# A change to a kernel

A Trainium2 kernel in raw Bass. Each change is traced through the code before it is run; then its result is given, and at the end why.

## The inputs

From the reference program:

~~~python
kernel_name = 'mk_gps_d1_gnn_r8_2ac593'
~~~

The reference program's inputs, by name, type and shape:

~~~text
x: float32 [1250, 512]
src: int32 [21250]
dst: int32 [21250]
L0_gnn_W1: float32 [512, 512]
L0_gnn_b1: float32 [512]
L0_gnn_W2: float32 [512, 512]
L0_gnn_b2: float32 [512]
L0_mix_Wq: float32 [512, 512]
L0_mix_Wkv: float32 [1024, 512]
L0_ffn_ln_scale: float32 [512]
L0_ffn_ln_bias: float32 [512]
L0_ffn_shared_in_w: float32 [2048, 512]
L0_ffn_shared_out_w: float32 [512, 1024]
L0_ffn_shared_out_b: float32 [512]
L0_ffn_expert_in_w: float32 [2048, 512]
L0_ffn_expert_out_weight: float32 [8, 512, 1024]
L0_ffn_expert_out_bias: float32 [8, 512]
L0_ffn_group_gate_w: float32 [2, 512]
L0_ffn_expert_gate_w: float32 [8, 512]
L0_ffn_group_bias: float32 [2]
L0_ffn_expert_bias: float32 [8]
~~~

## The kernel

This version passes the check below. Parts that the changes do not touch are left out, as marked.

~~~python
from contextlib import ExitStack
import numpy as np
import concourse.bass as bass
from concourse import mybir
F32 = mybir.dt.float32
F16 = mybir.dt.float16
I32 = mybir.dt.int32
U32 = mybir.dt.uint32
ALU = mybir.AluOpType
ACT = mybir.ActivationFunctionType
AX = mybir.AxisListType
N_NODES, D, HEADS, HID = 1250, 512, 8, 1024
N_EDGES = 21250
P = 125
T = N_NODES // P
KB = D // 128
HB = HID // 128
EXPERTS, GROUPS, PER_GROUP = 8, 2, 4
GATES = GROUPS + EXPERTS
CHUNKS = N_EDGES // P
HALF = CHUNKS // 2
COLS = [(0, 417), (417, 417), (834, 416)]
WIDE = 3 * 417
UNIT = 2048
MAX_TILES = (2 * N_NODES + EXPERTS * 127) // 128
# ... lines 26 to 35 stand in the diff
S_G = 2.0 ** -4
S_H = 2.0 ** 4
LN_EPS = 1e-5
ATT_EPS = 1e-6
IN_RANGE = "the tables of the chunk search stay within the chunks"
CO_SHIFT = 4096
class Region:
    def __init__(self, nc, start, size):
        self.nc, self.at, self.end = nc, start, start + size
    def put(self, name, shape, dt):
        size = int(np.prod(shape[1:])) * (2 if dt == F16 else 4)
        t = self.nc.alloc_sbuf_tensor_at(name, list(shape), dt, offset=self.at, align_bytes=4)
        self.at += (size + 3) // 4 * 4
        assert self.at <= self.end, (name, self.at, self.end)
        return t
def gps_layer(nc, d, out, hid_dram):
    with ExitStack() as ctx:
        base = (nc.sbuf_base + 31) // 32 * 32
# ... lines 54 to 56 left out
        def slots(first, n=1):
            return region(base + first * slot_bytes, n * slot_bytes)
        top = base + 16 * slot_bytes
        r_x = region(top, T * D * 4)
        r_stage = region(r_x.end, 2 * UNIT * 4)
        r_f = region(r_stage.end, T * D * 4)
        r_g = region(r_f.end, 20000)
        small = region(r_g.end, nc.sbuf_usable_end - r_g.end)
        wslots = slots(0, 16).put("wslots", [128, 16, 2, UNIT], F16)
        x_sb = r_x.put("x_sb", [P, T, D], F32)
        stage = r_stage.put("stage", [128, 2, UNIT], F32)
        def again(r):
            return region(r.end - size_of[r], size_of[r])
        size_of = {r_f: T * D * 4, r_g: 20000}
        xn = r_f.put("xn", [P, 2, T, D], F16)
        xnT = r_g.put("xnT", [128, 2, KB, N_NODES], F16)
# ... lines 73 to 83 stand in the diff
        dsti = r.put("dsti", [P, CHUNKS], I32)
        srcf = r.put("srcf", [P, CHUNKS + 2], F32)
        dstf = r.put("dstf", [P, CHUNKS + 2], F32)
        dst2 = r.put("dst2", [HALF, 2, P], I32)
        diag = r.put("diag", [HALF, 4, HALF], F16)
        mnmx = r.put("mnmx", [HALF, 4], F32)
        rngf = r.put("rngf", [T, 4, CHUNKS], F32)
        cup = r.put("cup", [T, 2, CHUNKS], F32)
# ... lines 92 to 107 stand in the diff
        rbuf = region(*spare).put("rbuf", [128, 2, 417], F32)
        adjT = region(r_q.end - 424, 3 * slot_bytes + 424).put("adjT", [P, T, N_NODES], F16)
        fT = again(r_f).put("fT", [128, 2, KB, N_NODES], F16)
        r = again(r_g)
        z2 = r.put("z2", [P, 2, D], F32)
        ft = r.put("ft", [128, 2, KB, P], F32)
        hot_p = r.put("hot_p", [P, 2 * T, 128], F16)
        hot_j = r.put("hot_j", [P, 2 * T, 4, JW], F16)
        lg = r.put("lg", [P, T, GATES], F32)
        identf = r.put("identf", [128, 128], F32)
        r = region(*spare)
        cntT = r.put("cntT", [EXPERTS + 1, N_NODES], F16)
        mask16 = r.put("mask16", [P, T, EXPERTS], F16)
# ... lines 121 to 141 stand in the diff
        y = r.put("y", [128, 2, D], F32)
        pad0 = r.put("pad0", [128, D], F32)
        heT = again(r_g).put("heT", [128, 2, 2, HB, 128], F16)
        ident = small.put("ident", [128, 128], F16)
        tri = small.put("tri", [128, 128], F16)
        ones = small.put("ones", [128, 128], F16)
        onesf = small.put("onesf", [128, 2], F32)
        b1 = small.put("b1", [128, KB], F32)
        b1s = small.put("b1s", [128, KB], F32)
        lnp = small.put("lnp", [128, 2, KB], F32)
        lns = small.put("lns", [128, 2, KB], F32)
        gw = small.put("gw", [128, KB, GATES], F32)
        gb = small.put("gb", [P, GATES], F32)
# ... lines 155 to 158 left out
        ve = small.put("ve", [P, 2, 1], F32)
        sd = small.put("sd", [P, 2, 1], F32)
# ... lines 161 to 165 left out
        bias9 = small.put("bias9", [EXPERTS + 1, 2, D], F16)
# ... lines 167 to 172 left out
        ps = ctx.enter_context(nc.psum_tensor("ps", [128, 8, 512], F32))
        ps16 = ps[:, :, :].bitcast(F16)
        def sem(name):
            return ctx.enter_context(nc.semaphore(name))
        edge_in, x_in, small_in, stage_in = sem("edge_in"), sem("x_in"), sem("small_in"), sem("stage_in")
        b2_in, hid_out, acc_out, pad_out = sem("b2_in"), sem("hid_out"), sem("acc_out"), sem("pad_out")
        const_ok, const2_ok = sem("const_ok"), sem("const2_ok")
        w_hi, w_lo = sem("w_hi"), sem("w_lo")
# ... lines 181 to 187 left out
        ln_bn, ln_mv, ln_ve, ln_sd, ln_r, z_ok = (
            sem("ln_bn"), sem("ln_mv"), sem("ln_ve"), sem("ln_sd"), sem("ln_r"), sem("z_ok"))
# ... lines 190 to 198 left out
        f1_ps, g_act, g_lo = sem("f1_ps"), sem("g_act"), sem("g_lo")
        w2_ps, x1_done, zt_ps, ft_act, f_hi, f_lo, gate_ps, lg_done = (
            sem("w2_ps"), sem("x1_done"), sem("zt_ps"), sem("ft_act"), sem("f_hi"), sem("f_lo"),
            sem("gate_ps"), sem("lg_done"))
        ei_ps, ei_sil, ei_mul, ei_hi, ei_lo = (
            sem("ei_ps"), sem("ei_sil"), sem("ei_mul"), sem("ei_hi"), sem("ei_lo"))
# ... lines 205 to 218 left out
        def tiles(eng, step, peeled=1):
            for i in range(peeled):
                step(i)
            with eng.Fori(peeled, T // 2) as i:
                step(i)
        def later(i, b, n=1):
            return not isinstance(i, int) or 2 * i + b >= n
        @block.sync
        def _(sp):
# ... lines 228 to 231 left out
            sp.dma_start(x_sb[0:112, :, :], xv[0:112]).then_inc(x_in, 16)
            sp.dma_start(x_sb[112:P, :, :], xv[112:P]).then_inc(x_in, 16)
# ... lines 234 to 237 left out
            sp.dma_start(gw[:, :, :], d["gate_w"]).then_inc(small_in, 16)
            sp.dma_start(gb[:, :], d["gate_b"].broadcast_to((P, GATES))).then_inc(small_in, 16)
            sp.dma_start(bias_in[0:EXPERTS, :], d["expert_b"]).then_inc(small_in, 16)
            sp.dma_start(bias_in[EXPERTS:EXPERTS + 1, :], d["shared_b"]).then_inc(small_in, 16)
# ... lines 242 to 250 left out
        def _(pool):
# ... lines 252 to 254 left out
            pool.affine_select(out=ident[:, :], in_=ident[:, :], compare_op=ALU.not_equal, fill=1.0,
                               base=0, pattern=[[-1, 128]], channel_multiplier=1).then_inc(const_ok, 1)
            pool.affine_select(out=tri[:, :], in_=ones[:, :], compare_op=ALU.is_gt, fill=0.0,
                               base=0, pattern=[[1, 128]], channel_multiplier=-1).then_inc(const_ok, 1)
            exact = {"allow_small_or_imprecise_dtypes": True}
            pool.iota(cup[:, 0, :], [[1, CHUNKS]], base=1, channel_multiplier=0, **exact).then_inc(const_ok, 1)
            pool.iota(cup[:, 1, :], [[-1, CHUNKS]], base=CHUNKS, channel_multiplier=0, **exact).then_inc(const_ok, 1)
            pool.iota(even[:, :], [[2, HALF]], base=0, channel_multiplier=0, **exact).then_inc(const_ok, 1)
            pool.iota(tlo[:, :], [[P, 2]], base=0, channel_multiplier=P, **exact).then_inc(const_ok, 1)
            pool.iota(iota[:, :], [[1, WIDE + 1]], base=0, channel_multiplier=0, **exact).then_inc(const_ok, 1)
            pool.iota(node_id[:, :], [[P, T]], base=0, channel_multiplier=1, **exact).then_inc(const_ok, 1)
            pool.memset(onesf[:, :], 1.0).then_inc(const_ok, 1)
            pool.iota(pad_row[:, :], [[1, 1]], base=N_NODES, channel_multiplier=1, **exact).then_inc(const_ok, 1)
            pool.memset(srcf[:, CHUNKS:], -1.0).then_inc(const_ok, 1)
            pool.memset(dstf[:, CHUNKS:], -1.0).then_inc(const_ok, 1)
            def ln_low(i):
                for b in range(2):
# ... lines 272 to 274 left out
                    pool.tensor_tensor(xn[:, 1, t, :], z1[:, b, :], xn[:, 0, t, :], ALU.subtract)\
                        .then_inc(xn_lo, 1)
            tiles(pool, ln_low)
            pool.wait_ge(b2_in, 16)
            def add_att(i):
                for b in range(2):
                    t = 2 * i + b
                    pool.tensor_tensor(x_sb[:, t, :], x_sb[:, t, :], b2b[:, :], ALU.add).then_inc(att_added, 1)
                    pool.wait_ge(att_added, 2 * t + 1)
                    pool.wait_ge(o_done, t + 1)
                    pool.sem_inc(passed, 1)
# ... lines 286 to 294 stand in the diff
                        n = 2 * (2 * i + b) + j
                        pool.wait_ge(ei_hi, n + 1)
# ... lines 297 to 302 stand in the diff
                        n = 3 * m2 + c
                        pool.wait_ge(si_hi, 6 * u + n + 1)
                        pool.tensor_tensor(hsl[:, 2 * u + m2, at:at + w], h32_s[:, n % 2, 0:w],
                                           hsh[:, 2 * u + m2, at:at + w], ALU.subtract).then_inc(si_lo, 1)
            pool.wait_ge(slots_ok, 1)
            with pool.Fori(0, 4) as u:
# ... lines 309 to 311 left out
            pool.wait_ge(hid_out, 16 * T)
            pool.wait_ge(slots_ok, 1)
            def fetch(i, b):
                j = 2 * i + b
                pool.tensor_copy(gcur[:, b:b + 1], gidx[:, bass.ds(j, 1)]).then_inc(idx_ok, 1)
                pool.wait_ge(idx_ok, j + 1)
                pool.sem_inc(passed, 1)
                pool.indirect_dma_start(
                    out=got[:, b, :], out_offset=None, in_=hid_dram[:, :],
                    in_offset=bass.IndirectOffsetOnAxis(ap=gcur[:, b:b + 1], axis=0)).then_inc(got_ok[b], 16)
            def put(i, b):
                j = 2 * i + b
                pool.tensor_copy(scur[:, b:b + 1], sidx[:, bass.ds(j, 1)]).then_inc(idx2_ok, 1)
                pool.wait_ge(idx2_ok, j + 1)
                pool.wait_ge(y_ok, j + 1)
                if later(i, b):
                    pool.wait_ge(added, 16 * j)
                pool.sem_inc(passed, 1)
                pool.indirect_dma_start(
                    out=out[:, :], out_offset=bass.IndirectOffsetOnAxis(ap=scur[:, b:b + 1], axis=0),
                    in_=y[:, b, :], in_offset=None, compute_op=ALU.add).then_inc(added, 16)
# ... lines 333 to 350 left out
        def _(act):
            def split_hi(u, slot, half=None):
                half = u % 2 if half is None else half
                act.wait_ge(stage_in, 16 * (u + 1))
                act.activation(wslots[:, slot, 0, :], stage[:, half, :], ACT.Copy, scale=S_W).then_inc(w_hi, 1)
            act.wait_ge(edge_in, 48)
            act.activation(dstf[:, 0:CHUNKS], dsti[:, :], ACT.Copy).then_inc(edges_f, 1)
            act.activation(srcf[:, 0:CHUNKS], srci[:, :], ACT.Copy).then_inc(edges_f, 1)
            act.wait_ge(small_in, n_small)
            act.activation(bias9[:, 0, :], bias_in[:, :], ACT.Copy, scale=S_W).then_inc(bias_hi, 1)
            act.activation(b1s[:, :], b1[:, :], ACT.Copy, scale=S_G).then_inc(par_ok, 1)
            act.activation(lns[:, :, :], lnp[:, :, :], ACT.Copy, scale=S_F).then_inc(par_ok, 1)
            def turn_out(t):
# ... lines 364 to 366 left out
                act.activation(o, v, ACT.Copy).then_inc(adj_out, 1)
            act.wait_ge(tab_ok, 1)
            split_hi(U_WK, SLOT_WK)
            def count_rows(i):
                for b in range(2):
                    t = 2 * i + b
                    act.wait_ge(ln_ve, t + 1)
                    act.activation(sd[:, b, :], ve[:, b, :], ACT.Sqrt).then_inc(ln_sd, 1)
# ... lines 375 to 379 left out
                    act.activation(a_row[:, b, 0:WIDE].rearrange("p (c w) -> p c w", c=3),
                                   ps[0:P, 3 * b:3 * b + 3, 0:417], ACT.Copy).then_inc(a_copied, 1)
# ... lines 382 to 384 left out
                    act.activation(xn[:, 0, t, :], z1[:, b, :], ACT.Copy).then_inc(xn_hi, 1)
# ... lines 386 to 393 left out
            def xcol(t):
                act.wait_ge(xcol_ps, t + 1)
                act.activation(xnT[:, :, :, bass.ds(t * P, P)],
                               ps[:, 6:8, 0:4 * P].rearrange("p a (k n) -> p a k n", k=KB),
                               ACT.Copy).then_inc(xcol_out, 1)
            act.wait_ge(bias_lo, 1)
            xcol(0)
            def keys(i, last=False):
                for b in range(2):
# ... lines 403 to 409 left out
                    act.activation(ebuf[0:P, b, :], ps[0:P, 2 * b, :], ACT.Relu,
                                   scale=-1 / (S_X * S_W)).then_inc(k_neg, 1)
                    act.activation(kbuf[:, b, :], ps[0:P, 2 * b, :], ACT.Relu, scale=1 / (S_X * S_W))
                    act.wait_ge(k_neg, t + 1)
                    act.activation(ebuf[0:P, b, :], ebuf[0:P, b, :], ACT.Exp, scale=-1.0).then_inc(k_act, 1)
# ... lines 415 to 419 left out
            def queries(i):
                for m2 in range(2):
                    for c, (at, w) in enumerate(COLS):
# ... lines 423 to 427 left out
                        act.activation(ebuf[:, n % 2, 0:w], ps[:, bank, 0:w], ACT.Relu,
                                       scale=-1 / (S_X * S_W)).then_inc(q_neg, 1)
                        act.activation(qT[:, 2 * i + m2, at:at + w], ps[:, bank, 0:w], ACT.Relu,
                                       scale=1 / (S_X * S_W))
                        act.wait_ge(q_neg, 6 * i + n + 1)
                        act.activation(ebuf[:, n % 2, 0:w], ebuf[:, n % 2, 0:w], ACT.Exp,
                                       scale=-1.0).then_inc(q_act, 1)
# ... lines 435 to 437 left out
            act.dma_start(b2b[:, :], d["b2"].broadcast_to((P, D))).then_inc(b2_in, 16)
            def sums(i):
                for m2 in range(2):
                    act.wait_ge(n_ps, 2 * i + m2 + 1)
                    for c, (at, w) in enumerate(COLS):
                        bank = [4, 5, 6, 7, 0, 1][3 * m2 + c]
                        act.activation(h1T[:, 0, 2 * i + m2, at:at + w], ps[:, bank, 0:w], ACT.Copy,
                                       scale=S_G / S_X).then_inc(n_hi, 1)
# ... lines 446 to 449 left out
            for u in range(4):
                split_hi(U_SIN + u, SLOT_SIN + u)
            act.wait_ge(par_ok, 2)
            def hidden(i):
                for m2 in range(2):
                    m = 2 * i + m2
                    for c, (at, w) in enumerate(COLS):
                        n = 3 * m2 + c
                        act.wait_ge(f1_ps, 6 * i + n + 1)
                        if not isinstance(i, int) or i or n >= 2:
                            act.wait_ge(g_lo, 6 * i + n - 1)
                        act.activation(rbuf[:, n % 2, 0:w], ps[:, 2 + n, 0:w], ACT.Relu,
                                       scale=1 / S_W, bias=b1s[:, m:m + 1])
                        act.activation(r1T[:, 0, m, at:at + w], ps[:, 2 + n, 0:w], ACT.Relu,
                                       scale=1 / S_W, bias=b1s[:, m:m + 1]).then_inc(g_act, 1)
            hidden(0)
# ... lines 466 to 516 stand in the diff
            act.wait_ge(slots_ok, 1)
            act.wait_ge(eid_ok, 1)
            def sin(u, first):
                split_hi(U_EXP + 2 + u, 2 + u)
                for m2 in range(2):
                    for c, (at, w) in enumerate(COLS):
# ... lines 523 to 526 left out
                        act.activation(sil_s[:, n % 2, 0:w], ps[:, 2 * c, 0:w], ACT.Silu,
                                       scale=1 / (S_F * S_W)).then_inc(si_sil, 1)
                        act.wait_ge(si_mul, 6 * u + n + 1)
                        act.activation(hsh[:, 2 * u + m2, at:at + w], h32_s[:, n % 2, 0:w], ACT.Copy)\
                            .then_inc(si_hi, 1)
            sin(0, True)
            with act.Fori(1, 4) as u:
                sin(u, False)
            act.wait_ge(cnt_ps, 1)
            for g, n in ((0, 4), (1, 4), (2, 2)):
                act.activation(cntT[0:EXPERTS, g * 500:g * 500 + n * P], ps[0:EXPERTS, [6, 7, 0][g], 0:n * P],
# ... lines 538 to 545 stand in the diff
                    act.wait_ge(so_done, t + 1)
                    act.dma_start(out[bass.ds(t * P, P), :], acc[:, b, :]).then_inc(acc_out, 16)
            with act.Fori(0, T // 2) as i:
                sout(i)
            act.wait_ge(acc_out, 16 * T)
            def turned_hi(i, b):
                j = 2 * i + b
                act.wait_ge(tr_ps, j + 1)
                if later(i, b, 2):
                    act.wait_ge(ex_ps, j - 1)
                act.activation(heT[:, b, 0, :, :], ps16[:, 4 + 2 * b, :].rearrange("p (h n) -> p h n", h=HB),
                               ACT.Copy).then_inc(ht_hi, 1)
            def weighted(i, b):
                j = 2 * i + b
                act.wait_ge(ex_ps, j + 1)
                if later(i, b, 2):
                    act.wait_ge(added, 16 * (j - 1))
                act.activation(y[:, b, :], ps[:, b, :], ACT.Copy, scale=wsl[:, bass.ds(j, 1)]).then_inc(y_ok, 1)
            def routed(i, units):
                for b in range(2):
                    turned_hi(i, 1) if b == 0 else turned_hi(i + 1, 0)
                    if units:
                        split_hi(2 * i + (U_LATE + b), 2 * i + (SLOT_LATE + b), (U_LATE + b) % 2)
# ... lines 569 to 571 left out
            with act.Fori(1, LATE // 2) as i:
                routed(i, True)
            with act.Fori(LATE // 2, MAX_TILES // 2) as i:
# ... lines 575 to 577 left out
        def _(dve):
# ... lines 579 to 583 left out
            def split_lo(u, slot, half=None):
                half = u % 2 if half is None else half
                dve.wait_ge(w_hi, u + 1)
                dve.scalar_tensor_tensor(out=wslots[:, slot, 1, :], in0=stage[:, half, :], scalar=S_W,
                                         in1=wslots[:, slot, 0, :], op0=ALU.mult, op1=ALU.subtract)\
                   .then_inc(w_lo, 1)
            def stats(n, b, src, scale, add):
# ... lines 591 to 596 left out
                dve.tensor_scalar(ve[:, b, :], mv[:, b, 1:2], scale, add, ALU.mult, ALU.add).then_inc(ln_ve, 1)
            def normalise(n, b, src, dst, scale):
                dve.wait_ge(ln_sd, n + 1)
                dve.reciprocal(rst[:, b, 0:1], sd[:, b, :]).then_inc(ln_r, 1)
                dve.wait_ge(ln_r, 4 * n + 1)
                dve.tensor_scalar(rst[:, b, 1:2], ve[:, b, :], rst[:, b, 0:1], rst[:, b, 0:1],
                                  ALU.mult, ALU.mult).then_inc(ln_r, 1)
                dve.wait_ge(ln_r, 4 * n + 2)
                dve.tensor_scalar(rst[:, b, 2:3], rst[:, b, 1:2], -0.5, 1.5, ALU.mult, ALU.add).then_inc(ln_r, 1)
                dve.wait_ge(ln_r, 4 * n + 3)
                dve.tensor_scalar(rst[:, b, 3:4], rst[:, b, 2:3], rst[:, b, 0:1], scale,
                                  ALU.mult, ALU.mult).then_inc(ln_r, 1)
                dve.wait_ge(ln_r, 4 * n + 4)
                dve.tensor_scalar(dst, src, mv[:, b, 0:1], rst[:, b, 3:4],
                                  ALU.subtract, ALU.mult).then_inc(z_ok, 1)
# ... lines 612 to 676 left out
            dve.scalar_tensor_tensor(out=bias9[:, 1, :], in0=bias_in[:, :], scalar=S_W, in1=bias9[:, 0, :],
                                     op0=ALU.mult, op1=ALU.subtract).then_inc(bias_lo, 1)
# ... lines 679 to 700 left out
            for h, lo in ((0, 0), (1, 64)):
                rows = slice(lo, lo + 64)
                dve.tensor_scalar(kvd[rows, :, lo:lo + 64],
                                  ps[rows, 4, :].rearrange("p (a c) -> p a c", a=KB)[:, :, lo:lo + 64],
                                  float(N_NODES), None, ALU.mult)
                ins = dve.tensor_copy(kvd[rows, :, 128 + h:129 + h],
                                      ps[rows, 5, 0:8].rearrange("p (a c) -> p a c", a=KB)[:, :, 0:1])
            ins.then_inc(kvd_ok, 1)
            dve.wait_ge(q_done, 12)
            def attend(i):
                for b in range(2):
# ... lines 712 to 719 left out
                    if later(i, b, 2):
# ... lines 721 to 729 left out
            tiles(dve, attend)
            for m in range(KB):
                for c, (at, w) in enumerate(COLS):
                    bank = [4, 5, 6, 7, 0, 1][3 * (m % 2) + c]
                    dve.wait_ge(n_hi, 3 * m + c + 1)
                    dve.scalar_tensor_tensor(out=h1T[:, 1, m, at:at + w], in0=ps[:, bank, 0:w], scalar=S_G / S_X,
                                             in1=h1T[:, 0, m, at:at + w], op0=ALU.mult, op1=ALU.subtract)\
                       .then_inc(n_lo, 1)
            for u in range(4):
                split_lo(U_SIN + u, SLOT_SIN + u)
            for m in range(KB):
                for c, (at, w) in enumerate(COLS):
                    n = 3 * m + c
                    dve.wait_ge(g_act, n + 1)
                    dve.tensor_tensor(r1T[:, 1, m, at:at + w], rbuf[:, n % 2, 0:w], r1T[:, 0, m, at:at + w],
                                      ALU.subtract).then_inc(g_lo, 1)
            for u in range(2):
                split_lo(U_SOUT + u, SLOT_SOUT + u)
# ... lines 748 to 793 stand in the diff
                return rt[:, k, :, 0:n]
            def wide(ap, n):
                return ap.broadcast_to((P, T, n))
            pg = PER_GROUP
            in1st, in2nd, best = rt[:, 0, :, 0:1], rt[:, 0, :, 1:2], rt[:, 0, :, 2:3]
            second, total, inv = rt[:, 0, :, 3:4], rt[:, 0, :, 4:5], rt[:, 0, :, 5:6]
            c1, c2 = rt[:, 0, :, 6:7], rt[:, 0, :, 7:8]
            link(dve.tensor_tensor(in2nd, lg[:, :, 1:2], lg[:, :, 0:1], ALU.is_gt))
            link(dve.tensor_scalar(in1st, in2nd, -1.0, 1.0, ALU.mult, ALU.add))
            link(dve.tensor_tensor(plane(3, pg), lg[:, :, 2:2 + pg], wide(in1st, pg), ALU.mult))
            link(dve.tensor_tensor(plane(4, pg), lg[:, :, 2 + pg:2 + 2 * pg], wide(in2nd, pg), ALU.mult))
            link(dve.tensor_tensor(plane(3, pg), plane(3, pg), plane(4, pg), ALU.add))
            link(dve.tensor_reduce(best, plane(3, pg), AX.X, ALU.max))
            dve.tensor_tensor(plane(1, pg), plane(3, pg), wide(best, pg), ALU.subtract).then_inc(sel_ok, 1)
            link(dve.tensor_scalar(rt[:, 5, 0, 0:pg], iop[0:P, 0:pg], -1.0, float(pg), ALU.mult, ALU.add))
# ... lines 809 to 836 left out
            dve.memset(cntT[:, :], S_H)
            link(dve.tensor_scalar(thr[:, :], iop[0:P, 0:JW + 1], 128.0, None, ALU.mult))
            dve.nop().then_inc(const2_ok, 1)
            dve.wait_ge(rank_ps, 1)
            taken = rt[:, 7, :, :].rearrange("p t e -> p (t e)").rearrange("p (e k) -> p e k", e=EXPERTS)
            link(dve.tensor_tensor(
                taken, ps[0:P, 6, 128:136].rearrange("p (e k) -> p e k", k=1).broadcast_to((P, EXPERTS, T)),
                thr[:, 0:T].rearrange("p (e k) -> p e k", e=1).broadcast_to((P, EXPERTS, T)), ALU.is_gt))
# ... lines 845 to 853 left out
            link(dve.tensor_tensor(
                hits, rt[0:1, 8, 2:3, 1:EXPERTS].broadcast_to((1, JW, EXPERTS - 1)),
                iop[0:1, 0:JW].rearrange("p (j e) -> p j e", e=1).broadcast_to((1, JW, EXPERTS - 1)), ALU.is_le))
# ... lines 857 to 859 left out
            link(dve.tensor_tensor(plane(6), ps[0:P, 6, 0:T * EXPERTS].rearrange("p (t e) -> p t e", t=T),
                                   rt[:, 8, 4:5, :].broadcast_to((P, T, EXPERTS)), ALU.add))
# ... lines 862 to 871 left out
            dve.tensor_tensor(hot_p[:, :, :],
                              iop[0:P, :].rearrange("p (n j) -> p n j", n=1).broadcast_to((P, 2 * T, 128)),
                              p_f.rearrange("p (n j) -> p n j", j=1).broadcast_to((P, 2 * T, 128)), ALU.is_equal)
            link(dve.tensor_tensor(hot_j[:, :, 3, :], ge16[:, :, 0:JW], ge16[:, :, 1:], ALU.subtract))
# ... lines 876 to 878 left out
            link(dve.tensor_tensor(lo_f, tk[:, 4, :], c16[:, :], ALU.subtract))
            def spread(ap):
                return ap.rearrange("p (n j) -> p n j", j=1).broadcast_to((P, 2 * T, JW))
            for k in range(2):
                half = slice(k * T, (k + 1) * T)
                dve.tensor_tensor(hot_j[:, half, 0, :], hot_j[:, half, 3, :],
# ... lines 885 to 890 left out
            link(dve.tensor_scalar(wsl[:, :], wlo_s, 1 / (S_H * S_W), None, ALU.mult))
            link(dve.scalar_tensor_tensor(out=wsl[:, :], in0=whi_s, scalar=1 / (S_H * S_W), in1=wsl[:, :],
# ... lines 893 to 896 left out
            def sin(u, first):
                split_lo(U_EXP + 2 + u, 2 + u)
                for m2 in range(2):
                    for c, (at, w) in enumerate(COLS):
                        n = 3 * m2 + c
                        dve.wait_ge(si_sil, 6 * u + n + 1)
                        if not first or n >= 2:
                            dve.wait_ge(si_lo, 6 * u + n - 1)
                        dve.scalar_tensor_tensor(out=h32_s[:, n % 2, 0:w], in0=ps[:, 2 * c + 1, 0:w],
                                                 scalar=S_H / (S_F * S_W), in1=sil_s[:, n % 2, 0:w],
                                                 op0=ALU.mult, op1=ALU.mult).then_inc(si_mul, 1)
# ... lines 908 to 915 stand in the diff
                    t = 2 * i + b
                    dve.wait_ge(so_ps, t + 1)
                    if later(i, b):
                        dve.wait_ge(acc_out, 16 * t)
                    dve.scalar_tensor_tensor(out=acc[:, b, :], in0=ps[0:P, 6 + b, :], scalar=1 / (S_H * S_W),
                                             in1=x_sb[:, t, :], op0=ALU.mult, op1=ALU.add).then_inc(so_done, 1)
            tiles(dve, sout)
            def turned_lo(i, b):
                j = 2 * i + b
                dve.wait_ge(tr_ps, j + 1)
                if later(i, b, 2):
                    dve.wait_ge(ex_ps, j - 1)
                dve.tensor_copy(heT[:, b, 1, :, :], ps16[:, 5 + 2 * b, :].rearrange("p (h n) -> p h n", h=HB))\
                   .then_inc(ht_lo, 1)
            def routed(i, units):
                for b in range(2):
                    turned_lo(i, 1) if b == 0 else turned_lo(i + 1, 0)
                    if units:
                        split_lo(2 * i + (U_LATE + b), 2 * i + (SLOT_LATE + b), (U_LATE + b) % 2)
            turned_lo(0, 0)
            routed(0, True)
            with dve.Fori(1, LATE // 2) as i:
                routed(i, True)
            with dve.Fori(LATE // 2, MAX_TILES // 2) as i:
                routed(i, False)
        @block.tensor
        def _(pe):
            def product(out_ap, left, right, blocks, start=True, stop=True):
                for k in range(blocks):
                    for lh, rh in ((0, 0), (0, 1), (1, 0)):
                        ins = pe.matmul(out_ap, left(lh, k), right(rh, k), start=start and k + lh + rh == 0,
                                        stop=stop and k == blocks - 1 and lh == 1)
                return ins
            def weight(slot, h, k, at=0, n=512):
                return wslots[:, slot, h, k * 512 + at:k * 512 + at + n] if isinstance(at, int) else \
                    wslots[:, slot, h, bass.ds(at + k * 512, n)]
# ... lines 952 to 959 left out
            def turn(t, b, reused):
                pe.wait_ge(a_copied, t + 1)
                if reused:
# ... lines 963 to 1013 left out
            def keys(i, last=False):
                for b in range(2):
# ... lines 1016 to 1019 left out
                    for bank, s, done, free in ((2 * b, SLOT_WK, k_ps, k_act), (2 * b + 1, SLOT_WV, v_ps, v_done)):
                        if later(i, b, 2):
                            pe.wait_ge(free, t - 1)
                        product(ps[0:P, bank, :], lambda h, k: xnT[:, h, k, bass.ds(t * P, P)],
                                lambda h, k: weight(s, h, k), KB).then_inc(done, 1)
# ... lines 1025 to 1038 left out
            for m in range(KB):
                for c, (at, w) in enumerate(COLS):
# ... lines 1041 to 1043 left out
                    product(ps[:, [0, 1, 2, 3, 6, 7][n % 6], 0:w],
                            lambda h, k: weight(SLOT_WQ, h, k, m * 128, 128),
                            lambda h, k: xnT[:, h, k, at:at + w], KB).then_inc(q_ps, 1)
            pe.wait_ge(q_done, 12)
            pe.wait_ge(kvd_ok, 1)
            for t in range(T):
                if t >= 2:
                    pe.wait_ge(o_done, t - 1)
                for a in range(KB):
# ... lines 1053 to 1056 left out
            for m in range(KB):
# ... lines 1058 to 1070 left out
            for m in range(KB):
                for c, (at, w) in enumerate(COLS):
                    n = 3 * m + c
                    if n >= 6:
                        pe.wait_ge(g_act, n - 5)
                    product(ps[:, 2 + n % 6, 0:w], lambda h, k: weight(SLOT_W1, h, k, m * 128, 128),
# ... lines 1077 to 1127 stand in the diff
            pe.matmul(ps[0:P, 6, 0:T * EXPERTS], tri[0:P, 0:P], mask16[:, :, :], start=False, stop=True)
            pe.matmul(ps[0:P, 6, 128:128 + EXPERTS], ones[0:P, 0:P], before[:, T, :], start=True, stop=True)\
              .then_inc(rank_ps, 1)
            pe.wait_ge(hots_ok, 1)
            for n in range(2 * T):
                ins = pe.matmul(ps[:, 7, 0:4 * JW], hot_p[:, n, :], hot_j[:, n, :, :], start=n == 0,
# ... lines 1134 to 1136 left out
            def sin(u, first):
                for m2 in range(2):
                    for c, (at, w) in enumerate(COLS):
# ... lines 1140 to 1142 left out
                        for half in range(2):
                            ins = product(
                                ps[:, 2 * c + half, 0:w],
                                lambda h, k: wslots[:, SLOT_SIN + u, h,
                                                    ((m2 * 2 + half) * KB + k) * 128:((m2 * 2 + half) * KB + k + 1) * 128],
                                lambda h, k: fT[:, h, k, at:at + w], KB)
# ... lines 1149 to 1154 left out
            for t in range(T):
                ins = pe.matmul(ps[0:EXPERTS, [6, 7, 0][t // 4], (t % 4) * P:(t % 4 + 1) * P], mask16[:, t, :],
# ... lines 1157 to 1161 left out
            def sout(i):
                for b in range(2):
                    t = 2 * i + b
                    if later(i, b, 2):
                        pe.wait_ge(so_done, t - 1)
                    out_ap = ps[0:P, 6 + b, :]
                    for h in range(2):
                        pe.matmul(out_ap, cntT[:, bass.ds(t * P, P)], bias9[:, h, :], start=h == 0, stop=False)
                    product(out_ap, lambda h, k: (hsl if h else hsh)[:, k, bass.ds(t * P, P)],
                            lambda h, k: weight(SLOT_SOUT + k // 4, h, k % 4), HB, start=False).then_inc(so_ps, 1)
            tiles(pe, sout)
            def turn_rows(i, b):
                j = 2 * i + b
                pe.wait_ge(got_ok[b], 16 * i + 16)
                if later(i, b, 2):
# ... lines 1177 to 1183 left out
            def expert(i, b):
# ... lines 1185 to 1190 left out
                pe.wait_ge(w_lo, e * 2 + U_EXP + 2)
                product(ps[:, b, :], lambda h, k: heT[:, b, h, k, :],
                        lambda h, k: weight(e * 2 + k // 4, h, k % 4), HB).then_inc(ex_ps, 1)
# ... lines 1194 to 1249 left out
~~~

## The check

Each version is built for the chip and then run in the instruction-level simulator with its race detector on. The run must end, and the outputs must be finite and agree with the reference within bounds. A version can fail by a data race, a semaphore race, a deadlock, NaN or inf, wrong values, a read of memory that it has not written, or a refusal by the build. The simulator fills memory that was never written with NaN and refuses most reads of bytes that still belong to an earlier tile. The race detector takes semaphore waits and drains, with what follows from them, as order. Queue order serves between TensorE's matmuls and transposes, except in the row-tile case below; on another engine it does not order a compute instruction's write after an earlier compute instruction's read, whatever the distance. It also counts as data races, when nothing orders them, two engines on one PSUM bank and 32-partition quadrant, reads included; two matmuls from different row tiles of one tiling mode into one bank and quadrant; and two Pool instructions in which different Q7 cores both read or both write the same 16 partitions, the cores being counted from each operand's start partition. A wait on an engine's compute instruction covers its earlier compute instructions. Most reads of SBUF or PSUM bytes last written under another tensor's name are refused, padding included.

## Change 1, to the kernel above

~~~diff
--- before.py
+++ after.py
@@ -26,10 +26,10 @@
 JW = 32
 U_WK, U_WV, U_WQ, U_W1, U_W2, U_EIN, U_SIN, U_SOUT, U_EXP = 0, 1, 2, 3, 4, 5, 9, 13, 15
 N_UNITS = U_EXP + 2 * EXPERTS
-LATE = 6
+LATE = 8
 U_LATE = N_UNITS - LATE
-SLOT_WK, SLOT_WV, SLOT_WQ, SLOT_W1, SLOT_W2 = 6, 7, 8, 0, 1
-SLOT_EIN, SLOT_SIN, SLOT_SOUT, SLOT_LATE = 2, 6, 13, 16 - LATE
+SLOT_WK, SLOT_WV, SLOT_WQ, SLOT_W1, SLOT_W2 = 4, 5, 6, 14, 15
+SLOT_EIN, SLOT_SIN, SLOT_SOUT, SLOT_LATE = 0, 4, 11, 16 - LATE
 S_X = 2.0 ** 8
 S_F = 2.0 ** 6
 S_W = 2.0 ** 8
@@ -73,11 +73,11 @@
         h1T = again(r_g).put("h1T", [128, 2, KB, N_NODES], F16)
         r = again(r_g)
         bias_in = r.put("bias_in", [EXPERTS + 1, D], F32)
-        r = slots(2, 2)
+        r = slots(0, 2)
         hot_src = r.put("hot_src", [P, 4, WIDE + 1], F16)
         hot_dst = r.put("hot_dst", [P, 4, P + 1], F16)
         a_row = r.put("a_row", [P, 2, WIDE + 1], F16)
-        r = slots(4, 2)
+        r = slots(2, 2)
         hot_self = r.put("hot_self", [P, WIDE + 1], F16)
         z1 = r.put("z1", [P, 2, D], F32)
         srci = r.put("srci", [P, CHUNKS], I32)
@@ -92,16 +92,16 @@
         rsm = r.put("rsm", [T, 8], F32)
         rs16 = r.put("rs16", [T, 2], F16)
         even = r.put("even", [T, HALF], F32)
-        r = slots(9)
+        r = slots(7)
         kbuf = r.put("kbuf", [P, 2, D], F32)
         vbuf = r.put("vbuf", [P, 2, D], F32)
-        r = slots(9)
+        r = slots(7)
         kvd = r.put("kvd", [128, KB, 130], F32)
         b2b = r.put("b2b", [P, D], F32)
-        r_q = slots(10, 3)
+        r_q = slots(8, 3)
         qT = r_q.put("qT", [128, KB, N_NODES], F32)
         spare = (r_q.at, r_q.end - 424 - r_q.at)
-        r1T = slots(10, 3).put("r1T", [128, 2, KB, N_NODES], F16)
+        r1T = slots(8, 3).put("r1T", [128, 2, KB, N_NODES], F16)
         iota = region(*spare).put("iota", [P, WIDE + 1], F16)
         ebuf = region(*spare).put("ebuf", [128, 2, D], F32)
         att = region(*spare).put("att", [P, 2, D], F32)
@@ -121,21 +121,22 @@
         before = r.put("before", [P, T + 1, EXPERTS], F16)
         oh8 = r.put("oh8", [P, 2, T, EXPERTS], F32)
         tk = r.put("tk", [P, 8, 2 * T], F32)
-        r = slots(10, 2)
+        r = slots(14)
         sil = r.put("sil", [P, 2, D], F32)
         h32 = r.put("h32", [P, 2, D], F32)
+        r = slots(8, 2)
         rt = r.put("rt", [P, 12, T, EXPERTS], F32)
         iop = r.put("iop", [128, 128], F32)
         thr = r.put("thr", [P, JW + 1], F32)
         ge16 = r.put("ge16", [P, 2 * T, JW + 1], F16)
         c16 = r.put("c16", [P, 2 * T], F16)
         padw = r.put("padw", [128, JW], F32)
-        he = slots(15).put("he", [P, 2, 2, HID], F16)
-        r = slots(15)
+        he = slots(13).put("he", [P, 2, 2, HID], F16)
+        r = slots(13)
         sil_s = r.put("sil_s", [128, 2, 417], F32)
         h32_s = r.put("h32_s", [128, 2, 417], F32)
-        acc = slots(15).put("acc", [P, 2, D], F32)
-        hsh = slots(10, 3).put("hsh", [128, HB, N_NODES], F16)
+        acc = slots(13).put("acc", [P, 2, D], F32)
+        hsh = slots(8, 3).put("hsh", [128, HB, N_NODES], F16)
         hsl = again(r_g).put("hsl", [128, HB, N_NODES], F16)
         r = again(r_f)
         got = r.put("got", [128, 2, 2 * HID], F16)
@@ -286,9 +287,6 @@
                     pool.tensor_tensor(x_sb[:, t, :], x_sb[:, t, :], att[:, b, :], ALU.add)\
                         .then_inc(att_added, 1)
             tiles(pool, add_att)
-            pool.wait_ge(g_lo, 12)
-            pool.wait_ge(w2_ps, T)
-            pool.iota(iop[:, :], [[1, 128]], base=0, channel_multiplier=0, **exact).then_inc(const2_ok, 1)
             def ein_low(i):
                 for b in range(2):
                     for j in range(2):
@@ -297,6 +295,8 @@
                         pool.tensor_tensor(he[:, b, 1, j * 512:(j + 1) * 512], h32[:, j, :],
                                            he[:, b, 0, j * 512:(j + 1) * 512], ALU.subtract).then_inc(ei_lo, 1)
             tiles(pool, ein_low)
+            pool.wait_ge(w2_ps, T)
+            pool.iota(iop[:, :], [[1, 128]], base=0, channel_multiplier=0, **exact).then_inc(const2_ok, 1)
             def sin_low(u):
                 for m2 in range(2):
                     for c, (at, w) in enumerate(COLS):
@@ -466,51 +466,56 @@
             hidden(1)
             for u in range(2):
                 split_hi(U_SOUT + u, SLOT_SOUT + u)
-            def norm2(i):
-                for b in range(2):
-                    t = 2 * i + b
-                    act.wait_ge(ln_ve, T + t + 1)
-                    act.activation(sd[:, b, :], ve[:, b, :], ACT.Sqrt).then_inc(ln_sd, 1)
-                    if later(i, b):
-                        columns2(t - 1, 1 - b, later(i, b, 3))
             def columns2(t, b, reused):
                 act.wait_ge(zt_ps, t + 1)
                 if reused:
                     act.wait_ge(gate_ps, t - 1)
                     act.wait_ge(f_lo, t - 1)
                 for k in range(KB):
-                    ins = act.activation(ft[:, b, k, :], ps[:, 2 + b, k * P:(k + 1) * P], ACT.Identity,
+                    ins = act.activation(ft[:, b, k, :], ps[:, 6, k * P:(k + 1) * P], ACT.Identity,
                                          scale=lns[:, 0, k:k + 1], bias=lns[:, 1, k:k + 1])
                 ins.then_inc(ft_act, 1)
                 act.wait_ge(ft_act, t + 1)
                 act.activation(fT[:, 0, :, bass.ds(t * P, P)], ft[:, b, :, :], ACT.Copy).then_inc(f_hi, 1)
-            tiles(act, norm2)
-            columns2(T - 1, 1, True)
-            act.wait_ge(w2_ps, T)
+            def store_hidden(t, b):
+                act.wait_ge(ei_lo, 2 * t + 2)
+                act.dma_start(hid_dram[bass.ds(t * P, P), :].rearrange("p (h c) -> p h c", h=2),
+                              he[:, b, :, :]).then_inc(hid_out, 16)
+            def ein_silu(t, b, j, reused):
+                act.wait_ge(ei_ps, 2 * t + j + 1)
+                if reused:
+                    act.wait_ge(ei_mul, 2 * t + j - 1)
+                act.activation(sil[:, j, :], ps[0:P, 2 * j, :], ACT.Silu,
+                               scale=1 / (S_F * S_W)).then_inc(ei_sil, 1)
+            def ein_high(t, b, j):
+                act.wait_ge(ei_mul, 2 * t + j + 1)
+                act.activation(he[:, b, 0, j * 512:(j + 1) * 512], h32[:, j, :], ACT.Copy).then_inc(ei_hi, 1)
+            def norm2(i):
+                for b in range(2):
+                    t = 2 * i + b
+                    act.wait_ge(ln_ve, T + t + 1)
+                    act.activation(sd[:, b, :], ve[:, b, :], ACT.Sqrt).then_inc(ln_sd, 1)
+                    if later(i, b):
+                        ein_silu(t - 1, 1 - b, 0, later(i, b, 2))
+                        if later(i, b, 3):
+                            act.wait_ge(hid_out, 16 * (t - 2))
+                        if later(i, b, 2):
+                            store_hidden(t - 2, b)
+                        ein_high(t - 1, 1 - b, 0)
+                        ein_silu(t - 1, 1 - b, 1, later(i, b, 2))
+                    columns2(t, b, later(i, b, 2))
+                    if later(i, b):
+                        ein_high(t - 1, 1 - b, 1)
+            tiles(act, norm2, peeled=2)
+            ein_silu(T - 1, 1, 0, True)
+            act.wait_ge(hid_out, 16 * (T - 2))
+            store_hidden(T - 2, 0)
+            ein_high(T - 1, 1, 0)
+            ein_silu(T - 1, 1, 1, True)
+            ein_high(T - 1, 1, 1)
             for u in range(2):
                 split_hi(U_EXP + u, u)
-            def ein(i):
-                for b in range(2):
-                    t = 2 * i + b
-                    for j in range(2):
-                        n = 2 * t + j
-                        act.wait_ge(ei_ps, n + 1)
-                        if later(i, b):
-                            act.wait_ge(ei_mul, n - 1)
-                        act.activation(sil[:, j, :], ps[0:P, 4 * b + 2 * j, :], ACT.Silu,
-                                       scale=1 / (S_F * S_W)).then_inc(ei_sil, 1)
-                        if j == 0 and later(i, b, 2):
-                            act.wait_ge(hid_out, 16 * (t - 1))
-                        if j == 0 and later(i, b):
-                            act.wait_ge(ei_lo, 2 * t)
-                            act.dma_start(hid_dram[bass.ds((t - 1) * P, P), :].rearrange("p (h c) -> p h c", h=2),
-                                          he[:, 1 - b, :, :]).then_inc(hid_out, 16)
-                        act.wait_ge(ei_mul, n + 1)
-                        act.activation(he[:, b, 0, j * 512:(j + 1) * 512], h32[:, j, :], ACT.Copy).then_inc(ei_hi, 1)
-            tiles(act, ein)
-            act.wait_ge(ei_lo, 2 * T)
-            act.dma_start(hid_dram[(T - 1) * P:T * P, :].rearrange("p (h c) -> p h c", h=2),
-                          he[:, 1, :, :]).then_inc(hid_out, 16)
+            store_hidden(T - 1, 1)
             act.wait_ge(sel_ok, 1)
             act.activation(rt[:, 2, :, 0:PER_GROUP], rt[:, 1, :, 0:PER_GROUP], ACT.Exp).then_inc(sel_exp, 1)
             act.wait_ge(hid_out, 16 * T)
@@ -538,8 +543,8 @@
                                ACT.Copy, scale=S_H).then_inc(cnt_ok, 1)
             act.wait_ge(pad_ok, 1)
             act.dma_start(out[N_NODES:N_NODES + 128, :], pad0[:, :]).then_inc(pad_out, 16)
-            for u in range(4):
-                split_hi(U_EXP + 6 + u, 6 + u)
+            for u in range(6, 2 * EXPERTS - LATE):
+                split_hi(U_EXP + u, u)
             def sout(i):
                 for b in range(2):
                     t = 2 * i + b
@@ -748,46 +753,42 @@
             dve.wait_ge(att_added, 2 * T)
             dve.wait_ge(f1_ps, 12)
             dve.tensor_copy(identf[:, :], ident[:, :]).then_inc(identf_ok, 1)
-            def columns2(t, b):
-                dve.wait_ge(f_hi, t + 1)
-                dve.tensor_tensor(fT[:, 1, :, bass.ds(t * P, P)], ft[:, b, :, :], fT[:, 0, :, bass.ds(t * P, P)],
-                                  ALU.subtract).then_inc(f_lo, 1)
+            def ein_product(t, b, j, reused):
+                dve.wait_ge(ei_sil, 2 * t + j + 1)
+                if reused:
+                    dve.wait_ge(ei_lo, 2 * t + j - 1)
+                dve.scalar_tensor_tensor(out=h32[:, j, :], in0=ps[0:P, 2 * j + 1, :],
+                                         scalar=S_H / (S_F * S_W), in1=sil[:, j, :],
+                                         op0=ALU.mult, op1=ALU.mult).then_inc(ei_mul, 1)
+            def logits(t):
                 dve.wait_ge(gate_ps, t + 1)
-                dve.scalar_tensor_tensor(out=lg[:, t, :], in0=ps[0:P, 4 + b, 0:GATES], scalar=1 / S_F,
+                dve.scalar_tensor_tensor(out=lg[:, t, :], in0=ps[0:P, 7, 0:GATES], scalar=1 / S_F,
                                          in1=gb[:, :], op0=ALU.mult, op1=ALU.add).then_inc(lg_done, 1)
-            def normalise2(t, b, reused):
-                if reused:
-                    dve.wait_ge(zt_ps, t - 1)
-                normalise(T + t, b, x_sb[:, t, :], z2[:, b, :], 1.0)
             def norm2(i):
                 for b in range(2):
                     t = 2 * i + b
                     dve.wait_ge(w2_ps, t + 1)
-                    dve.scalar_tensor_tensor(out=x_sb[:, t, :], in0=ps[0:P, b, :], scalar=1 / (S_G * S_W),
+                    dve.scalar_tensor_tensor(out=x_sb[:, t, :], in0=ps[0:P, 4 + b, :], scalar=1 / (S_G * S_W),
                                              in1=x_sb[:, t, :], op0=ALU.mult, op1=ALU.add).then_inc(x1_done, 1)
                     dve.wait_ge(x1_done, t + 1)
                     stats(T + t, b, x_sb[:, t, :], 1.0 + LN_EPS, LN_EPS * LN_EPS)
                     if later(i, b):
-                        normalise2(t - 1, 1 - b, later(i, b, 3))
+                        logits(t - 1)
                     if later(i, b, 2):
-                        columns2(t - 2, b)
-            tiles(dve, norm2)
-            normalise2(T - 1, 1, True)
-            columns2(T - 2, 0)
-            columns2(T - 1, 1)
+                        dve.wait_ge(zt_ps, t - 1)
+                    normalise(T + t, b, x_sb[:, t, :], z2[:, b, :], 1.0)
+                    if later(i, b):
+                        for j in range(2):
+                            ein_product(t - 1, 1 - b, j, later(i, b, 2))
+                    dve.wait_ge(f_hi, t + 1)
+                    dve.tensor_tensor(fT[:, 1, :, bass.ds(t * P, P)], ft[:, b, :, :],
+                                      fT[:, 0, :, bass.ds(t * P, P)], ALU.subtract).then_inc(f_lo, 1)
+            tiles(dve, norm2, peeled=2)
+            logits(T - 1)
+            for j in range(2):
+                ein_product(T - 1, 1, j, True)
             for u in range(2):
                 split_lo(U_EXP + u, u)
-            def ein(i):
-                for b in range(2):
-                    for j in range(2):
-                        n = 2 * (2 * i + b) + j
-                        dve.wait_ge(ei_sil, n + 1)
-                        if later(i, b):
-                            dve.wait_ge(ei_lo, n - 1)
-                        dve.scalar_tensor_tensor(out=h32[:, j, :], in0=ps[0:P, 4 * b + 2 * j + 1, :],
-                                                 scalar=S_H / (S_F * S_W), in1=sil[:, j, :],
-                                                 op0=ALU.mult, op1=ALU.mult).then_inc(ei_mul, 1)
-            tiles(dve, ein)
             dve.wait_ge(const2_ok, 1)
             dve.wait_ge(lg_done, T)
             def plane(k, n=EXPERTS):
@@ -908,8 +909,8 @@
             sin(0, True)
             with dve.Fori(1, 4) as u:
                 sin(u, False)
-            for u in range(4):
-                split_lo(U_EXP + 6 + u, 6 + u)
+            for u in range(6, 2 * EXPERTS - LATE):
+                split_lo(U_EXP + u, u)
             dve.wait_ge(si_lo, 24)
             def sout(i):
                 for b in range(2):
@@ -1077,51 +1078,47 @@
                             lambda h, k: h1T[:, h, k, at:at + w], KB).then_inc(f1_ps, 1)
             pe.wait_ge(g_lo, 12)
             pe.wait_ge(identf_ok, 1)
+            pe.wait_ge(g_act, 12)
             def turn2(t, b, reused):
                 pe.wait_ge(z_ok, T + t + 1)
                 if reused:
-                    pe.wait_ge(ft_act, t - 1)
+                    pe.wait_ge(ft_act, t)
                 for k in range(KB):
-                    ins = pe.transpose(ps[:, 2 + b, k * P:(k + 1) * P], z2[:, b, k * 128:(k + 1) * 128],
+                    ins = pe.transpose(ps[:, 6, k * P:(k + 1) * P], z2[:, b, k * 128:(k + 1) * 128],
                                        identf[0:P, 0:P])
                 ins.then_inc(zt_ps, 1)
             def gates(t, b, reused):
                 pe.wait_ge(ft_act, t + 1)
                 if reused:
-                    pe.wait_ge(lg_done, t - 1)
+                    pe.wait_ge(lg_done, t)
                 for k in range(KB):
-                    ins = pe.matmul(ps[0:P, 4 + b, 0:GATES], ft[:, b, k, :], gw[:, k, :], start=k == 0,
+                    ins = pe.matmul(ps[0:P, 7, 0:GATES], ft[:, b, k, :], gw[:, k, :], start=k == 0,
                                     stop=k == KB - 1)
                 ins.then_inc(gate_ps, 1)
+            def ein(t, reused):
+                pe.wait_ge(f_lo, t + 1)
+                for j in range(2):
+                    if reused:
+                        pe.wait_ge(ei_mul, 2 * t + j - 1)
+                    for half in range(2):
+                        ins = product(ps[0:P, 2 * j + half, :],
+                                      lambda h, k: fT[:, h, k, bass.ds(t * P, P)],
+                                      lambda h, k: weight(SLOT_EIN + 2 * half + j, h, k), KB)
+                    ins.then_inc(ei_ps, 1)
             def norm2(i):
                 for b in range(2):
                     t = 2 * i + b
                     if later(i, b, 2):
                         pe.wait_ge(x1_done, t - 1)
-                    product(ps[0:P, b, :], lambda h, k: r1T[:, h, k, bass.ds(t * P, P)],
+                    product(ps[0:P, 4 + b, :], lambda h, k: r1T[:, h, k, bass.ds(t * P, P)],
                             lambda h, k: weight(SLOT_W2, h, k), KB).then_inc(w2_ps, 1)
                     if later(i, b):
-                        turn2(t - 1, 1 - b, later(i, b, 3))
-                    if later(i, b, 2):
-                        gates(t - 2, b, later(i, b, 4))
+                        gates(t - 1, 1 - b, later(i, b, 2))
+                        ein(t - 1, later(i, b, 2))
+                    turn2(t, b, later(i, b))
             tiles(pe, norm2, peeled=2)
-            turn2(T - 1, 1, True)
-            gates(T - 2, 0, True)
             gates(T - 1, 1, True)
-            pe.wait_ge(lg_done, T)
-            pe.wait_ge(f_lo, T)
-            def ein(i):
-                for b in range(2):
-                    t = 2 * i + b
-                    for j in range(2):
-                        if later(i, b, 2):
-                            pe.wait_ge(ei_mul, 2 * t + j - 3)
-                        for half in range(2):
-                            ins = product(ps[0:P, 4 * b + 2 * j + half, :],
-                                          lambda h, k: fT[:, h, k, bass.ds(t * P, P)],
-                                          lambda h, k: weight(SLOT_EIN + 2 * half + j, h, k), KB)
-                        ins.then_inc(ei_ps, 1)
-            tiles(pe, ein)
+            ein(T - 1, True)
             pe.wait_ge(ei_mul, 2 * T)
             pe.wait_ge(rank_in, 1)
             pe.matmul(ps[0:P, 6, 0:T * EXPERTS], ones[0:P, 0:P], before[:, 0:T, :], start=True, stop=False)
~~~

### Trace

1. Hunks in order.
 - Constants: LATE 6→8; WK/WV/WQ to slots 4, 5, 6; W1/W2 to 14, 15; EIN 0-3, SIN 4-7, SOUT 11-12, SLOT_LATE 8.
 - Memory: the hot buffers, kbuf, kvd, qT, r1T, he, sil_s, acc and hsh move down two slots. sil/h32 move to slot 14, and rt and the rest to slots 8-9.
 - Pool: the iota of iop now follows ein_low.
 - ACT, DVE, PE: norm2 and ein are merged. W2 uses banks 4/5, the transpose bank 6, the gate bank 7, ein banks 0-3.
 - Expert units placed after sin: range(6, 8).

2. Does the new map collide? A slot is 2·2048·2 = 8192 B. sil and h32 take 2·512·4 = 4096 B each, 8192 together, exactly slot 14. adjT starts at `r_q.end - 424` and takes 10·1250·2 = 25000 = 3·8192 + 424 B, so it ends where slot 14 starts; W1 and W2 are clear of it. WK/WV/WQ, EIN, SIN, SOUT and the buffers they share with all shift by two, so their overlaps stay the same. The group in slots 8-9 is rt 3840, iop 512, thr 132, ge16 1320, c16 40, padw 128, far below 16384.

3. W1 against sil in slot 14: the first write of sil waits for ei_ps 1, issued after all FFN1 products and complete after them in PE order. W2 in slot 15 is next written by unit 30 in the late loop, after `act.wait_ge(acc_out, 16 * T)`.

4. Expert slots against SIN 4-7: `split_hi(U_EXP + 2 + u, 2 + u)` now writes slot 4 at u=2 and slot 5 at u=3. At u=2 ACT has passed si_mul 12. That product follows Silu of sin(1), which needs sin(1)'s matmuls, so sin(0)'s reads of slot 4 are over. At u=3, sin(1)'s reads of slot 5 are over likewise. Slots 6 and 7 are written after cnt_ps, which PE raises after sin. split_lo follows w_hi. The wait in front of Silu is left out, but the hunk does not alter it. Slots 2-3 held EIN 2-3, done by ei_ps 20.

5. Late units: U_LATE = 23, experts 4-7, slots 8-15. hsh (8-10), SOUT (11-12) and acc (13) are free after acc_out. Fori(1, 4) reaches slot 15. Could an expert be wanted before its late unit? Before tile 2i must finish, experts up to 3+i are placed. With no empty expert, tile j belongs to expert ≤ j, and 2i ≤ 3+i for i ≤ 3; from i=4, 7 is the maximum. Expert sizes average about 312 rows, so tiles advance slower still. No hang shows.

6. PE, t=0: g_act 12 and g_lo 12 free banks 2-7 of FFN1. The product goes to bank 4, then turn2(0) waits z_ok T+1. t=1: bank 5; gates(0) waits ft_act 1; ein(0) waits f_lo 1; turn2(1) waits z_ok T+2 and ft_act 1. t=2: x1_done 1 frees bank 4; gates(1) waits lg_done 1; ein(1) waits ei_mul 1, then 2, which are exactly tile 0's j=0 and j=1. Banks 0/1 before that: `sums` readers on ACT and DVE precede f_hi and f_lo, so f_lo 1 orders them.

7. Can the three engines block each other? Trip t=1. DVE: w2_ps 2, x1, stats, logits(0) on gate_ps 1, normalise on ln_sd, then ein_product(0,0) on ei_sil 1. ACT: Sqrt, ein_silu(0,0) on ei_ps 1, ein_high on ei_mul 1, ein_silu(0,1), columns2(1) on zt_ps 2, ein_high(0,1). PE needs f_lo 1 for ein(0), raised at the end of DVE's t=0, whose f_hi 1 needs only turn2(0). z_ok for tile 1 precedes the products on DVE, and turn2(1) follows ein(0), so DVE's last wait f_hi 2 is met.
 Trip t=5: DVE's product waits ei_lo 7 and 8, which need ei_hi 7 and 8, both issued by ACT by the end of t=4. PE's ein(4) waits ei_mul 7 and 8, issued in DVE's t=4. No cycle.

8. Buffers of two.
 - ft[b]: columns2(t) waits gate_ps t-1 and f_lo t-1, covering gates, the DVE read and, through f_hi, ACT's own Copy read.
 - z2[b]: zt_ps t-1.
 - Bank 6: ft_act t. Bank 7: lg_done t for gates(t). Both are the previous use.
 - sil[j]: ei_mul 2t+j-1. h32[j]: ei_lo 2t+j-1, which follows ei_hi and so ACT's read.
 - mv[b], rst[b]: write after read on DVE itself. After normalise(t-2), DVE passed f_hi t-1, which follows zt_ps and z_ok of that tile. Ordered.

9. he and hid_out: at t=2, store 0 is issued after ei_lo 2. At t=3, hid_out 16, the sole issued store, then store 1. ein_high(2) into he[0] follows that wait, so tile 0's store is finished. At t=9, hid_out 112 covers stores 0-6, then store 7. Tail: hid_out 128, store 8, ein_high(9) into he[1], free since store 7 ended; store 9 after ei_lo 20. Every intermediate wait equals all increments issued by then, so two DMAs cannot confuse it. Pool and ACT later wait for 160.

10. Removed waits. PE's `lg_done, T`: bank 7 is next written after ei_mul 20, and logits(9) precedes those products on DVE. PE's `f_lo, T`: ein(9) waits f_lo 10. ACT's `w2_ps, T` before slots 0-1: those now hold EIN 0-1, and ein_silu(9, 1, 1) waits ei_ps 20. Pool's `g_lo, 12`: w2_ps T follows PE's g_lo wait, and iop replaces r1T only after every W2 read. DVE takes const2_ok before touching rt.

11. Bank 6 for rank: gates(9) waited ft_act 10. Banks 4/5 for sin: the last x1 read precedes ei_mul 20 on DVE. Operand kinds are unchanged: fp32 transposes to PSUM, one PSUM input per DVE instruction, Pool without PSUM, as the Trainium skill's PSUM page requires.

12. Forecast: no fault found. The riskiest new access is ACT's write of slot 4 while sin runs; the si_mul chain of sin(1) closes it. The he reuse comes next, closed by `act.wait_ge(hid_out, 16 * (t - 2))`. The unseen SP loading loop leaves some doubt.

Verdict before the run: it passes the check (chance of passing: 87 in 100).

### Result

The version passed the check.

## Why change 1 passed

A near version failed with a data race:

~~~text
RaceCondition: Single-core race (core 0)
WRITE(wslots_49) without proper synchronization with prior op READ(hsh_108) which is PE instruction #2946, but this WRITE is only synchronized with PE instructions through #2942.
Prior Instruction I-5706 :  PE Matmult out=[dt.float32@ps_set+3072:[[4096, 125], [1, 512]]] in=[dt.float16@wslots_49_set+47104:[[65536, 128], [1, 512]], dt.float16@hsh_108_set:[[10000, 128], [1, 125]]] start_tensor_calc=False stop_tensor_calc=False tile_size=(128, 128) tile_position=(0, 0) 
[cut]
~~~

From that version to this one:

~~~diff
--- before.py
+++ after.py
@@ -544,6 +544,6 @@
             act.wait_ge(pad_ok, 1)
             act.dma_start(out[N_NODES:N_NODES + 128, :], pad0[:, :]).then_inc(pad_out, 16)
-            for u in range(4):
-                split_hi(U_EXP + 6 + u, 6 + u)
+            for u in range(6, 2 * EXPERTS - LATE):
+                split_hi(U_EXP + u, u)
             def sout(i):
                 for b in range(2):
@@ -910,6 +910,6 @@
             with dve.Fori(1, 4) as u:
                 sin(u, False)
-            for u in range(4):
-                split_lo(U_EXP + 6 + u, 6 + u)
+            for u in range(6, 2 * EXPERTS - LATE):
+                split_lo(U_EXP + u, u)
             dve.wait_ge(si_lo, 24)
             def sout(i):
~~~

With `LATE = 8`, the early expert units must stop before slot 8, because `hsh = slots(8, 3)` holds the shared expert's hidden rows until `sout` has read them. `range(6, 2 * EXPERTS - LATE)` is `range(6, 8)`: units 21 and 22 go to slots 6 and 7. SIN reads of those slots end before `act.wait_ge(cnt_ps, 1)` passes. `SLOT_LATE` is 8 and `U_LATE` is 23, so slots 8 to 15 are filled only after `act.wait_ge(acc_out, 16 * T)`, when `sout` is finished.

The near version kept `range(4)`, so ACT and DVE wrote slots 6 to 9 ahead of their own `sout` code, with no wait for PE's `sout` reads of `hsh`. Its message fits: the weight offset 47104 is 11·4096 + 2048, the low half of slot 11, which is `SLOT_SOUT`. The output is bank 6 and the `hsh` offset is 0, so the read is `sout` at t=0, k=0. Those `hsh` bytes open slot 8, in its high half, so the write is likely ACT's `split_hi` into slot 8; the message does not name it. Before the change, `LATE` was 6 and `hsh` began at slot 10, so the same loop stopped just below it.

The rule comes from the message and the check: a write over bytes that another engine still has to read needs a wait that covers that read.

The trace in hindsight. The forecast was right. Steps 4 and 5 decide it together: the early writes end at slots 6 and 7, and `hsh` in slots 8-10 is overwritten only after `acc_out`. Step 12 ranks slot 4 as riskiest, while the near version broke at slot 8; the line that keeps the early loop off it, `range(6, 8)`, was already read in step 1, and the late wait in step 5. Step 4 relies on the wait in front of Silu, which the printed code leaves out; the pass agrees with that reliance. Step 5 rested on a guess that no expert is empty; the pass shows no hang for the drawn inputs only. The doubt about the unseen SP loading loop is settled for this simulator run. Nothing was run on a chip.

To carry over. When a slot map shifts and the count of late-loaded units changes, recompute the first and last slot of each early loading loop against every buffer still live there, here `hsh` until `sout` ends.
